# A change to a kernel

A Trainium2 kernel in raw Bass. Each change is traced through the code before it is run; then its result is given, and at the end why.

## The inputs

The reference program's inputs, by name, type and shape:

~~~text
x: float32 [4, 1024, 256]
ctx_768: float32 [4, 64, 192]
L0_xattn_Wq1: float32 [256, 1024]
L0_xattn_Wk1: float32 [256, 1024]
L0_xattn_Wv1: float32 [256, 1024]
L0_xattn_Wo1: float32 [1024, 256]
L0_xattn_bo1: float32 [256]
L0_xattn_Wq2: float32 [256, 1024]
L0_xattn_Wk2: float32 [192, 1024]
L0_xattn_Wv2: float32 [192, 1024]
L0_xattn_Wo2: float32 [1024, 256]
L0_xattn_bo2: float32 [256]
L0_xattn_Wp: float32 [256, 2048]
L0_xattn_bp: float32 [2048]
L0_xattn_W2: float32 [1024, 256]
L0_xattn_b2: float32 [256]
L0_xattn_g1: float32 [256]
L0_xattn_be1: float32 [256]
L0_xattn_g2: float32 [256]
L0_xattn_be2: float32 [256]
L0_xattn_g3: float32 [256]
L0_xattn_be3: float32 [256]
~~~

## The kernel

This version passes the check below. Parts that the changes do not touch are left out, as marked.

~~~python
from collections import namedtuple
from contextlib import ExitStack
import concourse.bass as bass
from concourse import mybir
from concourse.alu_op_type import AluOpType as ALU
F32 = mybir.dt.float32
F32R = mybir.dt.float32r
ACT = mybir.ActivationFunctionType
AX = mybir.AxisListType
PART = 128
BANK = 512
EPS = 1e-5
SEMAPHORES = """
# ... lines 14 to 18 left out
    scored attended acc_folded last_folded summed out1_product scored2 turned2 out2_product up_product down_product
    ctx_copied wq2T_in_v keys2_v ln_stats ln_agg ln_rstd ln_rows ln_negated hT_full_v hT_lo keys_changed split_lo first_queries_lo row_max max_in max_turned
    sum_totalled sum_inverted sum_inverse oT_scaled oT_hi oT_lo wo1_made_a wo1_lo wo1_stored wo1_lo_stored wo1_hi wo1_again wo1_last x1_added x2_added soft_max soft_sub soft_sum soft_inverse p2T_v gated u_lo y_added
# ... lines 22 to 28 left out
    def wait_ge(self, semaphore, value):
        if self.seen.get(semaphore.name, 0) < value:
            self.engine.wait_ge(semaphore, value)
            self.seen[semaphore.name] = value
def numbered(keys):
    return {key: i + 1 for i, key in enumerate(keys)}
def block_kernel(nc, x, ctx, Wq1, Wk1, Wv1, Wo1, bo1, Wq2, Wk2, Wv2, Wo2, bo2, Wp, bp, W2, b2,
# ... lines 36 to 47 left out
    TILES = N // PART
    CHUNKS = N // BANK
# ... lines 50 to 55 left out
    BC = PAIRS * CHUNKS
    NC = B * BC
    PRING = PAIRS + 1
    ARING = 2
    NT = B * TILES
    ROUNDS = NC * TILES
# ... lines 62 to 65 left out
    with stack:
        def sb(name, shape, dt=F32):
            return stack.enter_context(nc.sbuf_tensor(name, shape, dt))
        def ps(name, shape):
            return stack.enter_context(nc.psum_tensor(name, shape, F32))
        def overlay(*specs):
            with ExitStack() as scope:
                return [scope.enter_context(nc.sbuf_tensor(n, [PART, *shape], dt)) for n, shape, dt in specs]
        ident = sb("ident", [PART, PART])
        eps = sb("eps", [PART, 1])
        fetched = sb("fetched", [PART, B + 2])
        cols = sb("cols", [PART, 6, KT])
        bp_col = sb("bp_col", [PART, 2 * FT])
        rows = sb("rows", [PART, 3, DIM])
        xres = sb("xres", [PART, 2, TILES, DIM])
        hT = sb("hT", [PART, 2, KT, N], F32R)
        xn = sb("xn", [PART, TPC, DIM])
        stats = sb("stats", [PART, TPC, 6])
        mv1 = sb("mv1", [PART, TILES, 2])
        mv2 = sb("mv2", [PART, NT, 2])
        mv3 = sb("mv3", [PART, NT, 2])
        sd = sb("sd", [PART, NT])
        rs1 = sb("rs1", [PART, TILES])
        rs2 = sb("rs2", [PART, NT])
        rs3 = sb("rs3", [PART, NT])
        negmean = sb("negmean", [PART, TILES])
        nmax = sb("nmax", [PART, 2, TPC, CHUNKS])
        pick = sb("pick", [PART, PART], F32R)
        mask = sb("mask", [PART, TPC])
        SQUARE = 32
# ... lines 96 to 104 stand in the diff
            ("vT", [TILES, BANK], F32),
            ("acc", [ARING, 2, BANK], F32),
            ("shift", [BANK], F32R),
            ("qk1", [4 * N + BANK], F32R),
            ("sums", [2, BANK], F32),
            ("qk0", [4 * N + BANK], F32R),
            ("maxima_T", [PART], F32),
            ("raw_qk", [2, KT, PART], F32),
            ("wqk", [2, 2, 2, KT, PART], F32R),
            ("raw_v", [KT, BANK], F32),
            ("wv", [2, KT, BANK], F32R),
            ("wo1", [PAIRS, DIM], F32R))
        _, qk1_whole, _, qk0_whole = overlay(
            ("before_qk", [PRING * N + 3 * TILES * BANK + (2 * ARING + 1) * BANK], F32), ("qk1_whole", [4 * N + BANK], F32),
            ("sums_between", [2 * BANK], F32), ("qk0_whole", [4 * N + BANK], F32))
        PAIR = BANK // 2
        queries_whole = [tile[:, N:2 * N] for tile in (qk0_whole, qk1_whole)]
        keys_whole = [tile[:, 2 * N:3 * N].rearrange("p (c n) -> p c n", c=CHUNKS) for tile in (qk0_whole, qk1_whole)]
        queries1 = [tile[:, 0:2 * N].rearrange("p (w n) -> p w n", w=2) for tile in (qk0, qk1)]
        keys_lo = [tile[:, 2 * N:3 * N].rearrange("p (c n) -> p c n", c=CHUNKS) for tile in (qk0, qk1)]
        keys_hi = [tile[:, 3 * N:].rearrange("p (c n) -> p c n", c=CHUNKS) for tile in (qk0, qk1)]
        def key_part(P, w, r, jt):
            c, t = divmod(jt, TPC)
            start = t * PART if w else (t + 2) % TPC * PART
            return (keys_lo if w else keys_hi)[P % 2][r, c, start:start + PART]
        _, *places = overlay(("oT_kept", [PRING, N], F32),
                             *((f"oT_part{n}", [PAIRS, PART], F32R) for n in range(4)))
        oT_parts = (places[0:2], places[2:4])
# ... lines 133 to 136 left out
        _, wo1_in = overlay(
            ("kept_all", [(PRING + TILES) * N + TILES * BANK + (2 * ARING + 5) * BANK + 8 * N + PART
# ... lines 139 to 196 left out
        banks = {"S0a": SC[0][:, 0:BANK], "S0b": SC[0][:, BANK:], "S1a": SC[1][:, 0:BANK],
                 "S1b": SC[1][:, BANK:], "T0": FS[:, 0:BANK], "T1": FS[:, BANK:], "PV": PX[:, 0:BANK], "PJ": PX[:, BANK:]}
# ... lines 199 to 244 left out
            return ((s.ln_rows_a, TPC * rows_of_a[key]) if key in rows_of_a
                    else (s.ln_rows, TPC * rows_of_v[key]))
        def turned_by(key, k=KT - 1):
            return KT * turn_of[key] + k + 1
        def xf_loads(n):
            return n // 4 + (1 if n % 4 < CHUNKS else 0) - (1 if n >= NCH else 0)
        def weights_of(P):
            c = (P % PAIRS) * PART
            return slice(c, c + PART)
        CTX_BANKS = ("S0a", "S0b", "S1a", "S1b", "PV", "PJ")
        TURN_BANKS = ("T0", "T1", "PV", "PJ")
        WQ2_BANKS = ("PV", "PJ", "S1a", "S1b")
        def fold_banks(n):
            return CTX_BANKS[2 * n % 6], CTX_BANKS[2 * n % 6 + 1]
        PASS_BANKS = (("T0", "PV"), ("T1", "PJ"))
        PASS_PAIRS = (FS, PX)
        def next_part(C, n):
            return C, n // CHUNKS, n % CHUNKS
        def passed(C, t, half):
            return TILES * C + CHUNKS * t + half + 1
        def next_norm(b, c):
            return (1, CHUNKS * (b + 1) + c) if b + 1 < B else (2, c)
        def slot(C):
            P, c = divmod(C, CHUNKS)
            (b, n), D = divmod(C, BC), C // (4 * CHUNKS)
            jobs, between = [], []
            if n - BC + 4 in range(CHUNKS if b + 1 < B else 1):
                between += [("ln", next_norm(b, n - BC + 4), k) for k in range(KT)]
# ... lines 273 to 280 stand in the diff
                jobs += [("qk", after, 1 - c, "PV")]
            if after < B * PAIRS:
                jobs += [("qk", after, 3 - c, "PJ")]
            return jobs + [("out1", *tile, through[i % len(through)]) for i, tile in enumerate(out1_tiles(C))]
# ... lines 285 to 290 stand in the diff
        def ring_pieces(b):
            first = PAIRS * b % PRING
            m = min(PAIRS, PRING - first)
            return [(slice(first, first + m), slice(0, m))] + [(slice(0, PAIRS - m), slice(m, PAIRS))] * (m < PAIRS)
        def last_out1(i):
            return "S0a" if i == 3 else ("PJ", "PV")[(i + (i == 2)) % 2]
        def products_bank(C):
            return "S0a" if C + 3 < NC else "T0" if C + 2 < NC else "PV"
        LAST = range(3, TILES)
        def last_part(t):
            return TILES * (B - 1) + t - LAST[0] + 1
        def v_slot(D, jt):
            return jt
        @block.tensor
        def _(e):
            need = Waits(e)
            free = dict.fromkeys(banks, ((s.const, 0),))
            def bank_free(*names):
                for name in names:
                    for semaphore, value in free[name]:
                        need.wait_ge(semaphore, value)
            def turn_half(key, k, bank):
                need.wait_ge(*rows_there(key))
                need.wait_ge(s.const, 3)
                bank_free(bank)
                for j in range(TPC):
                    last = e.transpose(banks[bank][:, j * PART:(j + 1) * PART],
                                       xn[:, j, k * PART:(k + 1) * PART], ident[:, :])
                last.then_inc(s.ln_turned, 1)
                free[bank] = ((s.hT_lo, turned_by(key, k)),)
            def turn_norm(key, through=("T0", "T1")):
# ... lines 322 to 326 left out
            def rouse(n):
                need.wait_ge(s.const, 1)
                for _ in range(n):
                    e.matmul(banks["S1b"][0:DH, 0:DH], sums[:, 0, 0:DH], sums[:, 0, 0:DH], start=True, stop=True)
            def context_turn():
                for a in range(2):
                    for k, rows_k in ((0, PART), (1, CREST)):
# ... lines 334 to 339 left out
                        free[bank] = ((s.ctx_copied, 2 * a + k + 1),) + (((s.ctx_copied_a, a + 1),) if k else ())
            def context_products(g):
# ... lines 342 to 351 left out
                for n in range(4 * g, 4 * g + 4):
                    i, p = CTX_ORDER[n]
                    bank = CTX_BANKS[n % 6]
                    r = slice(n % 2 * CREST, (n % 2 + 1) * CREST)
# ... lines 356 to 358 left out
                    free[bank] = ((s.kv2_a, n + 1),)
            def turn_wq2():
                for k in range(KT):
                    for h in range(PAIRS // 4):
# ... lines 363 to 370 left out
                        free[bank] = ((s.wq2T_in_v if h else s.wq2T_in, k + 1),)
            def fold_keys(p):
# ... lines 373 to 376 left out
                for k in range(KT):
                    for head, bank in enumerate(fold_banks(p)):
                        r = slice(head * DH, (head + 1) * DH)
# ... lines 380 to 382 left out
                for semaphore, bank in zip((s.keys2_v, s.keys2_a), fold_banks(p)):
                    free[bank] = ((semaphore, p + 1),)
            def fold_values(n):
# ... lines 386 to 388 left out
                for o in range(2):
                    p = 2 * half + o
                    need.wait_ge(s.kv2_a, ctx_of[1, p])
                    for head, bank in enumerate(fold_banks(n % 2)):
                        r = slice(head * DH, (head + 1) * DH)
# ... lines 394 to 396 left out
                for head, bank in enumerate(fold_banks(n % 2)):
                    free[bank] = ((s.values2_a, 2 * n + head + 1),)
            def project_qk(P, u, bank="PJ"):
# ... lines 400 to 412 left out
                free[bank] = ((s.split_lo, keys_of[P, u]) if u < 2 else queries_rest((P, u)) if (P, u) in FIRST_QUERIES
                              else (s.queries_kept, queries_of[P, u] - len(FIRST_QUERIES)),)
            def project_v(D, jt, bank="PJ"):
# ... lines 416 to 423 left out
                free[bank] = ((s.v_copied, TILES * D + jt + 1),)
            def first_score(C, t, half, head):
                P, c = C // CHUNKS, C % CHUNKS
                bank = PASS_BANKS[head][half]
# ... lines 428 to 430 left out
                q0, r = c * BANK + t * PART, slice(head * DH, (head + 1) * DH)
# ... lines 432 to 434 left out
                last.then_inc(first_scored[head], 1)
                free[bank] = ((s.row_max, passed(C, t, half)),)
            def score(R, part, head):
                C, jt = R // TILES, R % TILES
                P, c = C // CHUNKS, C % CHUNKS
                bank, r = SC[R % 2][:, head * BANK:(head + 1) * BANK], slice(head * DH, (head + 1) * DH)
                fresh = jt % TPC < 2
                if part < len(TERMS):
                    need.wait_ge(s.queries_hi, queries_of[P, 2 + c])
                    need.wait_ge(*queries_rest((P, 2 + c)))
                    need.wait_ge(s.split_hi, keys_of[P, jt // TPC])
                    need.wait_ge(s.split_lo, keys_of[P, jt // TPC])
                    if part == 0:
                        bank_free(f"S{R % 2}" + "ab"[head])
                    h, w = TERMS[part]
                    last = e.matmul(bank, key_part(P, h, r, jt), queries1[P % 2][r, w, c * BANK:(c + 1) * BANK],
                                    start=(fresh and part == 0), stop=(not fresh and part == len(TERMS) - 1),
                                    skip_group_check=not fresh)
                elif fresh:
                    need.wait_ge(s.shift_in, C + 1)
                    need.wait_ge(s.const, 8)
                    last = e.matmul(bank, pick[r, :], shift[r, :], start=False, stop=True)
                if part == len(TERMS) - (0 if fresh else 1):
                    last.then_inc(s.scored, 1)
                    free[f"S{R % 2}" + "ab"[head]] = ((s.exponential, R + 1),)
            def attend(R):
                C, jt = R // TILES, R % TILES
                D, p = C // (4 * CHUNKS), C // CHUNKS % 4
                need.wait_ge(s.v_copied, TILES * D + jt + 1)
                need.wait_ge(s.exponential, R + 1)
                bank = products_bank(C)
                if jt == 0:
                    bank_free(bank)
                for head in range(2):
                    c0 = p * PART + head * DH
                    last = e.matmul(banks[bank][head * DH:(head + 1) * DH, :], vT[:, v_slot(D, jt), c0:c0 + DH],
                                    pT[:, jt, head, :], start=(jt == 0), stop=(jt == TILES - 1))
# ... lines 472 to 485 stand in the diff
                bank_free(bank)
                for p in range(PAIRS):
                    last = e.matmul(banks[bank][:, 0:DIM], oT[:, (PAIRS * b + p) % PRING, t * PART:(t + 1) * PART],
                                    wo1_in[:, p, :], start=(p == 0), stop=(p == PAIRS - 1))
                last.then_inc(s.out1_product, 1)
                free[bank] = ((s.x1_added, TILES * b + t + 1),)
            def out1_last(t, bank):
                b, parts = B - 1, (oT_last_hi, oT_last_lo)
                need.wait_ge(s.wo1_last, 32)
                need.wait_ge(s.oT_hi, last_part(t))
                bank_free(bank)
                for i, (o, w) in enumerate(TERMS):
                    need.wait_ge(s.oT_lo, last_part(t) if o else 0)
                    for p in range(PAIRS):
                        last = e.matmul(banks[bank][:, 0:DIM], parts[o][:, p, :], wo1_last[:, w, p, :],
                                        start=(i == p == 0), stop=(i == 2 and p == PAIRS - 1))
                last.then_inc(s.out1_product, 1)
                free[bank] = ((s.x1_added, TILES * b + t + 1),)
            def out1(b, t, bank):
                weights = (wo1_hi, wo1[:, :, :].rearrange("p q n -> p (q n)"))
                need.wait_ge(s.wo1_hi, 16 * (b + 1))
                need.wait_ge(s.wo1_lo, 4)
                need.wait_ge(s.oT_hi, TILES * b + t + 1)
                bank_free(bank)
                for i, (o, w) in enumerate(TERMS):
                    need.wait_ge(s.oT_lo, TILES * b + t + 1 if o else 0)
                    for p in range(PAIRS):
# ... lines 513 to 516 left out
                free[bank] = ((s.x1_added, TILES * b + t + 1),)
            def whole_array(jobs):
                for job in jobs:
# ... lines 520 to 523 left out
                    elif job[0] == "sum":
                        sum_quads(*job[1:])
# ... lines 526 to 529 left out
            def score2(i):
# ... lines 531 to 546 left out
                free[f"S{i % 2}a"] = ((s.exp2_first, i + 1),)
                free[f"S{i % 2}b"] = ((s.soft_sub, i + 1),)
            def turn2(i):
                for half in range(2):
# ... lines 551 to 558 left out
                    free[bank] = ((s.p2T_v, 2 * i + half + 1),)
            def out2(i):
                bank, j = ("PJ", "PV")[i % 2], i // TILES
# ... lines 562 to 573 left out
                free[bank] = ((s.x2_added, i + 1),)
            def ffn_up(c, f, halves=(1, 0)):
                i = c * FT + f
                q, o = f * 4 // FT, f % (FT // 4) * PART
                for which in halves:
# ... lines 579 to 588 left out
                    free[bank] = ((s.gelu if which else s.gated, i + 1),)
            def ffn_down(c, j):
                bank = ("PV", "PJ")[j % 2]
# ... lines 592 to 597 left out
                        last = e.matmul(banks[bank][:, 0:DIM], uT[c % 2][:, o, f, j * PART:(j + 1) * PART],
                                        w2[:, h, f, :], start=(i == f == 0), stop=(i == 2 and f == FT - 1))
                last.then_inc(s.down_product, 1)
                free[bank] = ((s.y_added, TPC * c + j + 1),)
            rouse(10)
            context_turn()
            rouse(4)
            for g in range(4):
                context_products(g)
                if g == 2:
                    turn_norm((1, 0))
            turn_wq2()
            turn_half((1, 1), 0, "T0")
            for p in range(PAIRS):
                if p == 5:
                    turn_half((1, 1), 1, "T1")
                fold_keys(p)
            for u, bank in zip((0, 2, 1), CTX_BANKS):
                project_qk(0, u, bank)
            for n in range(PAIRS // 2 * (B // 2)):
                fold_values(n)
                for head in range(2):
                    first_score(*next_part(0, n), head)
            for i in range(TILES):
                project_v(0, i, ("S0a", "S0b", "S1a", "S1b")[i % 4])
            project_qk(0, 3, "PJ")
            project_qk(1, 0, "S1a")
            project_qk(1, 2, "S1b")
# ... lines 626 to 632 stand in the diff
                    if C + 1 < NC:
                        for head in range(2):
                            first_score(*next_part(C + 1, jt), head)
                for jt in range(TILES):
                    attend(TILES * C + jt)
                whole_array(slot(C))
            for i in range(NT + 3):
                if i == NT + 2:
                    ffn_up(0, 0, (1,))
                if i >= NT:
                    out2(i - 3)
                if 0 <= i - 2 < NT:
                    turn2(i - 2)
                if i < NT:
                    score2(i)
                if i % TPC in (2, 3) and i // TPC + 1 < NCH:
                    turn_half((2, i // TPC + 1), i % TPC - 2, ("PJ", "PV")[i % 2])
                if 3 <= i < NT:
                    out2(i - 3)
                if i in LAST:
                    out1_last(i, last_out1(i))
# ... lines 654 to 660 stand in the diff
                for f in range(FT):
                    if c < NCH:
                        ffn_up(c, f, (1, 0) if c or f else (0,))
                    if f == 5 and c + 1 < NCH:
                        turn_norm((3, c + 1))
                    if c and f % 2 == 1:
                        ffn_down(c - 1, f // 2)
        @block.vector
        def _(e):
            need = Waits(e)
            def ln_stats(src, mv_of, key):
                n, slot = stat_of[key], stat_of[key] % TPC
                need.wait_ge(s.ln_agg, n - TPC if n > TPC else 0)
                e.bn_stats(stats[:, slot, :], src).then_inc(s.ln_stats, 1)
                need.wait_ge(s.ln_stats, n)
                e.bn_aggr(mv_of, stats[:, slot, :]).then_inc(s.ln_agg, 1)
            def stats1(b, t):
                if b == 0 and t < TPC:
                    need.wait_ge(s.x_first_loaded, 16)
                else:
                    need.wait_ge(x_loaded[b % 2], 16 * (b // 2 + 1))
                ln_stats(xres[:, b % 2, t, :], mv1[:, t, :], (1, TILES * b + t))
            def ln_inverse(rs, root):
                need.wait_ge(s.ln_root, root_of[root])
                e.reciprocal(rs, sd[:, 0:rs.shape[-1]]).then_inc(s.ln_rstd, 1)
            def negate_means(mv, b):
                need.wait_ge(s.ln_turned, KT * CHUNKS * b)
                e.tensor_scalar(negmean[:, :], mv, -1.0, None, ALU.mult).then_inc(s.ln_negated, 1)
# ... lines 689 to 706 left out
            def turn_half(key, k, bank):
                hi, lo = (hT[:, w, k, key[1] % 2 * BANK:(key[1] % 2 + 1) * BANK] for w in range(2))
                need.wait_ge(s.hT_hi, turned_by(key, k))
                if (key, k) in full_v:
                    need.wait_ge(s.cols_loaded, 64)
                    which = key[0] - 1
                    e.tensor_scalar(banks[bank], banks[bank], cols[:, 2 * which, k:k + 1],
                                    cols[:, 2 * which + 1, k:k + 1], ALU.mult, ALU.add).then_inc(s.hT_full_v, 1)
# ... lines 715 to 718 left out
            def turn_norm(key, through=("T0", "T1")):
# ... lines 720 to 750 left out
                                ALU.subtract).then_inc(s.split_lo, 1)
            def split_first_queries(P, u, bank):
                span = slice((u - 2) * BANK, (u - 1) * BANK)
                need.wait_ge(s.queries_hi, queries_of[P, u])
                hi, lo = (queries1[P % 2][:, w, span] for w in range(2))
                e.scalar_tensor_tensor(lo, banks[bank], SCALE, hi.bitcast(F32), ALU.mult, ALU.subtract
                                       ).then_inc(s.first_queries_lo, 1)
            def split_qk(P, u, bank="PJ"):
                (change_keys if u < 2 else split_first_queries)(P, u, bank)
            def row_max(C, t, half):
                need.wait_ge(s.max_in, C)
                for head in range(2):
                    need.wait_ge(first_scored[head], passed(C, t, half))
                e.tensor_reduce(nmax[:, :, t, half], PASS_PAIRS[half][:, :].rearrange("p (h n) -> p h n", h=2), AX.X, ALU.max,
                                negate=True).then_inc(s.row_max, 1)
            def gather_max(C):
                need.wait_ge(s.row_max, passed(C, TPC - 1, CHUNKS - 1))
                need.wait_ge(s.max_turned, C)
                need.wait_ge(s.maxima_zeroed, 1)
                e.tensor_reduce(maxima[:, :, 0:TPC], nmax[:, :, :, :], AX.X, ALU.min).then_inc(s.max_in, 1)
            def turn_max(C):
                need.wait_ge(s.max_in, C + 1)
                need.wait_ge(s.const, 8)
                need.wait_ge(s.shift_in, C)
                for head in range(2):
                    for q in range(0, PART, SQUARE):
                        last = e.transpose(maxima_T[head * DH:head * DH + SQUARE, q:q + SQUARE],
                                           maxima[q:q + SQUARE, head, :])
# ... lines 779 to 805 stand in the diff
                e.tensor_tensor(lo, wo1_in[:, 2 * q:2 * q + 2, :], hi.bitcast(F32), ALU.subtract).then_inc(s.wo1_lo, 1)
            def out1(b, t, bank="PJ"):
                need.wait_ge(s.out1_product, TILES * b + t + 1)
                need.wait_ge(s.bias_added, bias_of[1, TILES * b + t])
                e.tensor_tensor(xres[:, b % 2, t, :], banks[bank][:, 0:DIM], xres[:, b % 2, t, :], ALU.add
                                ).then_inc(s.x1_added, 1)
                need.wait_ge(s.x1_added, TILES * b + t + 1)
                ln_stats(xres[:, b % 2, t, :], mv2[:, TILES * b + t, :], (2, TILES * b + t))
            def whole_array(jobs):
                for job in jobs:
                    if job[0] == "qk" and job[2] < 2:
                        change_keys(*job[1:])
                    elif job[0] == "sum":
                        invert_sums(*job[1:])
                    elif job[0] == "out1":
                        out1(*job[1:])
                    elif job[0] == "ln":
                        turn_half(*job[1:])
            def split_keys(k, half):
                hi, lo = (keys_hl[0][:, w, k, half * BANK:(half + 1) * BANK] for w in range(2))
                need.wait_ge(s.keys2_hi, k + 1)
                last = e.tensor_tensor(lo, lo.bitcast(F32), hi.bitcast(F32), ALU.subtract)
                if half:
                    last.then_inc(s.keys2_lo_v, 1)
            def soften2(i):
                P3 = probs[i % 3][:, :].rearrange("p (h m) -> p h m", h=HEADS)
                need.wait_ge(s.exp2, i + 1)
                e.tensor_reduce(lsum2[:, i % 2, HA:], P3[:, HA:], AX.X, ALU.add).then_inc(s.soft_sum, 1)
                need.wait_ge(s.soft_sum, i + 1)
                need.wait_ge(s.scaled2, max(i - 1, 0))
                e.reciprocal(rsum2[:, i % 2, :], lsum2[:, i % 2, :]).then_inc(s.soft_inverse, 1)
            def exponential2(i):
# ... lines 838 to 844 left out
                e.tensor_reduce(nm, s3, AX.X, ALU.max, negate=True).then_inc(s.soft_max, 1)
                if i % TPC in (2, 3) and i // TPC + 1 < NCH:
                    turn_half((2, i // TPC + 1), i % TPC - 2, ("PJ", "PV")[i % 2])
                need.wait_ge(s.soft_max, i + 1)
                need.wait_ge(s.turned2, 2 * (i - 2) if i >= 3 else 0)
                need.wait_ge(s.shift_in, NC)
                e.tensor_tensor(P3[:, HB:], s3[:, HB:], nm[:, HB:].unsqueeze(2).to_broadcast([PART, HB, M]), ALU.add
                                ).then_inc(s.soft_sub, 1)
            def turn2(i):
                need.wait_ge(s.attended, ROUNDS)
                need.wait_ge(s.acc_folded, NC)
# ... lines 856 to 860 left out
            def out2(i):
# ... lines 862 to 864 left out
                e.tensor_tensor(rows_of, banks[("PJ", "PV")[i % 2]][:, 0:DIM], rows_of, ALU.add
# ... lines 866 to 868 left out
            def ffn_up(c, f):
# ... lines 870 to 874 left out
                e.scalar_tensor_tensor(u_full[:, i % 3, :], banks[("S0b", "S1b")[f % 2]], bp_col[:, f:f + 1],
                                       gate[:, i % 4, :], ALU.add, ALU.mult).then_inc(s.gated, 1)
# ... lines 877 to 881 left out
            def ffn_down(c, j):
                need.wait_ge(s.down_product, TPC * c + j + 1)
                need.wait_ge(s.bias3_added, c + 1)
                e.tensor_tensor(xf[:, c % 4, j, :], banks[("PV", "PJ")[j % 2]][:, 0:DIM], xf[:, c % 4, j, :],
                                ALU.add).then_inc(s.y_added, 1)
# ... lines 887 to 893 left out
            turn_half((1, 0), 0, "T0")
# ... lines 895 to 897 left out
            for p in range(PAIRS):
                fold_keys(p)
                if p == 1:
                    turn_half((1, 0), 1, "T1")
# ... lines 902 to 908 left out
            split_qk(0, 3, "PJ")
            split_qk(1, 0, "S1a")
            split_qk(1, 2, "S1b")
            for C in range(NC):
                b, n = divmod(C, BC)
                if C + 1 < NC:
                    for i in range(TILES):
                        row_max(*next_part(C + 1, i))
                    gather_max(C + 1)
                    turn_max(C + 1)
                if C + 1 < NC:
                    fold_last(C)
                if C == NC - 1:
                    split_keys(0, 0)
                    split_keys(0, 1)
                    split_keys(1, 0)
                if 1 <= C <= 4:
                    split_wo1(C - 1)
                if C:
                    fold_sums(C - 1)
                if b + 1 < B and 5 <= n < 5 + TILES // 2:
                    stats1(b + 1, 2 * (n - 5))
                    stats1(b + 1, 2 * (n - 5) + 1)
                if n == BC - 6:
                    if b + 1 < B:
                        ln_inverse(rs1[:, :], (1, b + 1))
                        negate_means(mv1[:, :, 0], b + 1)
                    else:
                        ln_inverse(rs2[:, 0:NT - TILES], (2, 0))
# ... lines 938 to 944 stand in the diff
                    fold_last(NC - 1)
                    fold_sums(NC - 1)
                if 0 <= i - 1 < NT:
                    soften2(i - 1)
                if i >= NT:
                    out2(i - 3)
                if 0 <= i - 2 < NT:
                    turn2(i - 2)
                if i < NT:
                    exponential2(i)
                if 3 <= i < NT:
                    out2(i - 3)
                if i in (TPC + 1, 2 * TPC + 1):
                    c = i // TPC + 1
                    ln_inverse(rs2[:, NT - TILES + i - TPC - 1:NT - TILES + i - 1], (2, B - 3 + c))
                    norm2(c, range(TPC))
# ... lines 961 to 967 stand in the diff
                    ln_inverse(rs3[:, 0:NT - TILES], (3, 0))
                if i in (NT - 2, NT - 1):
                    norm3(0, (2 * (i - NT + 2), 2 * (i - NT + 2) + 1))
                if i == NT:
                    turn_norm((3, 0), ("S0a", "S0b"))
            ln_inverse(rs3[:, NT - TILES:], (3, 1))
            for c in range(NCH + 1):
                for f in range(FT):
                    if c < NCH:
                        ffn_up(c, f)
                    if f == 3 and c + 1 < NCH:
                        norm3(c + 1)
                    if f == 5 and c + 1 < NCH:
                        turn_norm((3, c + 1))
                    if c and f % 2 == 1:
                        ffn_down(c - 1, f // 2)
        @block.scalar
        def _(e):
            need = Waits(e)
            def ln_root(var, root, stat):
                need.wait_ge(s.ln_agg, stat_of[stat])
                need.wait_ge(s.const, 4)
                need.wait_ge(s.ln_rstd, root_of[root] - 1)
                e.activation(sd[:, 0:var.shape[-1]], var, ACT.Sqrt, bias=eps[:, 0:1]).then_inc(s.ln_root, 1)
            def norm_rows(key, src, rs, t0):
                need.wait_ge(s.ln_negated, key[1] // CHUNKS if key[0] == 1 else B)
                need.wait_ge(s.ln_rstd, root_of[key[0], key[1] // CHUNKS])
                need.wait_ge(s.ln_turned, KT * turn_of[key])
# ... lines 996 to 1037 left out
            def turn_norm(key, through=("T0", "T1")):
# ... lines 1039 to 1062 left out
            def fold_values(n):
# ... lines 1064 to 1066 left out
                for head, bank in enumerate(fold_banks(n % 2)):
                    e.copy(values2[:, b2, 2 * half:2 * half + 2, head, :],
                           banks[bank].rearrange("p (o n) -> p o n", o=2)).then_inc(s.values2_a, 1)
            def split_qk(P, u, bank="PJ"):
# ... lines 1071 to 1073 left out
                if u >= 2:
                    span = slice((u - 2) * BANK, (u - 1) * BANK)
# ... lines 1076 to 1087 left out
            def round_queries(P, u):
                span = slice((u - 2) * BANK, (u - 1) * BANK)
                need.wait_ge(s.queries_kept, queries_of[P, u] - len(FIRST_QUERIES))
                e.copy(queries1[P % 2][:, 0, span], queries_whole[P % 2][:, span]).then_inc(s.queries_hi, 1)
            def copy_v(D, jt, bank="PJ"):
# ... lines 1093 to 1098 left out
            def exponential(R):
# ... lines 1100 to 1102 left out
                if R >= TILES:
                    need.wait_ge(s.attended, R - TILES + 1)
                    need.wait_ge(s.probs_added, ADDS * (R // TILES - 1) + min(max(jt, 1), ADDS))
                    if jt == TILES - 1:
                        need.wait_ge(s.last_folded, R // TILES)
                e.activation(pT[:, jt].rearrange("p h n -> p (h n)"), SC[R % 2][:, :], ACT.Exp
# ... lines 1109 to 1131 left out
            def split_oT(C, b, t):
                j = t % TPC
                need.wait_ge(s.oT_scaled, BC * (b + 1) - (1 if t < TPC else 0))
# ... lines 1135 to 1142 left out
            def split_last(t):
                b = B - 1
                need.wait_ge(s.oT_scaled, BC * B - (1 if t < TPC else 0))
                need.wait_ge(s.out1_product, TILES * b + (t if t > LAST[0] else 0))
                need.wait_ge(s.acc_folded, NC)
# ... lines 1148 to 1150 left out
            def whole_array(jobs):
                for job in jobs:
# ... lines 1153 to 1168 left out
            def exponential2(i):
# ... lines 1170 to 1175 left out
                need.wait_ge(s.shift_in, NC)
# ... lines 1177 to 1205 left out
            for n in range(2 * PAIRS):
# ... lines 1207 to 1209 left out
                if n == 11:
                    turn_half((1, 0), 0, "T0")
                    ln_root(mv1[:, TPC:, 1], (1, B), (1, TILES - 1))
            turn_wq2()
            turn_half((1, 0), 1, "T1")
            for p in range(PAIRS):
                if p == 2:
                    turn_half((1, 1), 0, "T0")
                if p == 6:
                    turn_half((1, 1), 1, "T1")
# ... lines 1220 to 1229 left out
            split_qk(0, 3, "PJ")
            split_qk(1, 0, "S1a")
            split_qk(1, 2, "S1b")
            for C in range(NC):
# ... lines 1234 to 1245 left out
                if C == NC - 2:
# ... lines 1247 to 1252 left out
                if C + 1 < NC:
# ... lines 1254 to 1260 left out
            for i in range(NT + 3):
                if 0 <= i - 2 < NT:
                    turn2(i - 2)
                if i % TPC in (2, 3) and i // TPC + 1 < NCH:
                    turn_half((2, i // TPC + 1), i % TPC - 2, ("PJ", "PV")[i % 2])
# ... lines 1266 to 1288 left out
        def _(e):
# ... lines 1290 to 1308 left out
            def add_bias1(i):
                b, t0 = i // CHUNKS, i % CHUNKS * TPC
                for t in range(t0, t0 + TPC):
                    need.wait_ge(*rows_there((1, i)))
                    need.wait_ge(s.rows_loaded, 48)
                    e.tensor_tensor(xres[:, b % 2, t, :], xres[:, b % 2, t, :], rows[:, 0, :], ALU.add
                                    ).then_inc(s.bias_added, 1)
            def add_bias2(i, slots):
                for j in slots:
                    need.wait_ge(*rows_there((2, i)))
                    e.tensor_tensor(xf[:, i % 4, j, :], xf[:, i % 4, j, :], rows[:, 1, :], ALU.add
                                    ).then_inc(s.bias_added, 1)
            def add_bias3(i):
                need.wait_ge(*rows_there((3, i)))
                need.wait_ge(s.rows_loaded, 48)
                e.tensor_tensor(xf[:, i % 4], xf[:, i % 4], rows[:, 2:3, :].to_broadcast([PART, TPC, DIM]), ALU.add
                                ).then_inc(s.bias3_added, 1)
            def split_queries(P, u):
                span = slice((u - 2) * BANK, (u - 1) * BANK)
                need.wait_ge(s.queries_hi, queries_of[P, u])
                e.tensor_tensor(queries1[P % 2][:, 1, span], queries_whole[P % 2][:, span],
                                queries1[P % 2][:, 0, span].bitcast(F32), ALU.subtract).then_inc(s.queries_lo, 1)
            def add_probs(R):
                C, jt = R // TILES, R % TILES
                total = acc[:, C % ARING]
                need.wait_ge(s.exponential, R + 1)
                if jt == 1:
                    need.wait_ge(s.acc_folded, C - ARING + 1 if C >= ARING else 0)
                    e.tensor_tensor(total, pT[:, jt - 1], pT[:, jt], ALU.add).then_inc(s.probs_added, 1)
                else:
                    need.wait_ge(s.probs_added, ADDS * C + jt - 1)
# ... lines 1340 to 1346 stand in the diff
                j = t % TPC
                hi, lo = oT_parts[t % 2]
                need.wait_ge(s.oT_hi, TILES * b + t + 1)
                if j < 2:
                    need.wait_ge(s.attended, TILES * C + 2 * j + 2)
                    need.wait_ge(s.probs_added, ADDS * C + 2 * j + 1)
                else:
                    need.wait_ge(s.out1_product, TILES * b + t - 1)
                for there, pairs in ring_pieces(b):
                    last = e.tensor_tensor(lo[:, pairs, :], oT[:, there, t * PART:(t + 1) * PART],
                                           hi[:, pairs, :].bitcast(F32), ALU.subtract)
                last.then_inc(s.oT_lo, 1)
            def split_last(t):
                b = B - 1
                need.wait_ge(s.oT_hi, last_part(t))
                need.wait_ge(s.out1_product, TILES * b + (t if t > LAST[0] else 0))
                need.wait_ge(s.acc_folded, NC)
                for there, pairs in ring_pieces(b):
                    last = e.tensor_tensor(oT_last_lo[:, pairs, :], oT[:, there, t * PART:(t + 1) * PART],
                                           oT_last_hi[:, pairs, :].bitcast(F32), ALU.subtract)
                last.then_inc(s.oT_lo, 1)
            def scale2(i):
                P3 = probs[i % 3][:, :].rearrange("p (h m) -> p h m", h=HEADS)
                need.wait_ge(s.soft_inverse, i + 1)
                e.tensor_tensor(P3, P3, rsum2[:, i % 2, :].unsqueeze(2).to_broadcast([PART, HEADS, M]), ALU.mult
                                ).then_inc(s.scaled2, 1)
            def split_keys(j, k, half):
                hi, lo = (keys_hl[j % 2][:, w, k, half * BANK:(half + 1) * BANK] for w in range(2))
# ... lines 1375 to 1382 left out
            def split_ffn(n):
# ... lines 1384 to 1386 left out
                if n % 2:
                    part = slice(q * f4, (q + 1) * f4)
# ... lines 1389 to 1392 left out
            e.memset(sums[:, 0, 0:DH], 1.0).then_inc(s.const, 1)
# ... lines 1394 to 1404 left out
            e.tensor_tensor(mask[:, :], ident[:, 0:TPC], ident[:, DH:DH + TPC], ALU.add).then_inc(s.mask_made, 1)
            e.memset(maxima[:, :, :], 0.0).then_inc(s.maxima_zeroed, 1)
            e.tensor_tensor(quads[:, 0:SQUARE], ident[:, 0:SQUARE], ident[:, SQUARE:2 * SQUARE], ALU.add
                            ).then_inc(s.quads_made, 1)
            for q in (2, 3):
                need.wait_ge(s.quads_made, q - 1)
                e.tensor_tensor(quads[:, 0:SQUARE], quads[:, 0:SQUARE], ident[:, q * SQUARE:(q + 1) * SQUARE], ALU.add
                                ).then_inc(s.quads_made, 1)
            need.wait_ge(s.quads_made, 3)
            e.tensor_copy(quads[:, SQUARE:].rearrange("p (q n) -> p q n", n=SQUARE),
                          quads[:, 0:SQUARE].unsqueeze(1).to_broadcast([PART, 3, SQUARE])).then_inc(s.quads_made, 1)
# ... lines 1416 to 1422 left out
            for C in range(NC):
# ... lines 1424 to 1432 left out
                for jt in range(1, TILES):
# ... lines 1434 to 1438 left out
                    if C == NC - 1 and jt in (2, 4):
# ... lines 1440 to 1442 left out
            for i in range(NT + 3):
                if i == 3:
                    scale_oT(NC - 1)
# ... lines 1446 to 1463 left out
        def _(e):
# ... lines 1465 to 1467 left out
            def load_x_first(c):
                t = slice(c * TPC, (c + 1) * TPC)
# ... lines 1470 to 1498 left out
            def load_values2(j):
# ... lines 1500 to 1502 left out
                for head in range(2):
                    e.dma_start(values[j % 2][1][head * DH:(head + 1) * DH, :, :].bitcast(F32),
                                values2_dram[half * M:(half + 1) * M, b2, :, head, :]).then_inc(s.values2_loaded, 16)
# ... lines 1506 to 1512 left out
            for i, w in enumerate((Wk2, Wv2)):
                for half in range(2):
                    part = slice(half * INNER // 2, (half + 1) * INNER // 2)
                    rest = slice(half * INNER // 4, (half + 1) * INNER // 4)
# ... lines 1517 to 1532 left out
            for i, v in enumerate((bo1, bo2, b2)):
                e.dma_start(rows[:, i, :], v.rearrange("(a n) -> a n", a=1).to_broadcast([PART, DIM])
# ... lines 1535 to 1584 left out
            need.wait_ge(s.shift_in, NC)
# ... lines 1586 to 1588 left out
            for w, parts in enumerate((wo1_dram, wo1_lo_dram)):
                e.dma_start(wo1_last[:, w].bitcast(F32).rearrange("p q n -> p (q n)"), parts).then_inc(s.wo1_last, 16)
            need.wait_ge(s.probs_added, ADDS * NC)
            need.wait_ge(s.last_folded, NC)
# ... lines 1593 to 1613 left out
            for i in range(NCH):
                b, t0 = ORDER[FORDER[i] // CHUNKS], FORDER[i] % CHUNKS * TPC
                pieces = [slice(0, TPC)] if i + 1 < NCH else [slice(j, j + 1) for j in range(TPC)]
# ... lines 1617 to 1647 left out
~~~

## The check

Each version is built for the chip and then run in the instruction-level simulator with its race detector on. The run must end, and the outputs must be finite and agree with the reference within bounds. A version can fail by a data race, a semaphore race, a deadlock, NaN or inf, wrong values, a read of memory that it has not written, or a refusal by the build. The simulator fills memory that was never written with NaN and refuses most reads of bytes that still belong to an earlier tile. The race detector takes semaphore waits and drains, with what follows from them, as order. Queue order serves between TensorE's matmuls and transposes, except in the row-tile case below; on another engine it does not order a compute instruction's write after an earlier compute instruction's read, whatever the distance. It also counts as data races, when nothing orders them, two engines on one PSUM bank and 32-partition quadrant, reads included; two matmuls from different row tiles of one tiling mode into one bank and quadrant; and two Pool instructions in which different Q7 cores both read or both write the same 16 partitions, the cores being counted from each operand's start partition. A wait on an engine's compute instruction covers its earlier compute instructions. Most reads of SBUF or PSUM bytes last written under another tensor's name are refused, padding included.

## Change 1, to the kernel above

~~~diff
--- before.py
+++ after.py
@@ -96,9 +96,9 @@
         maxima = sb("maxima", [PART, 2, SQUARE])
         QB = BANK // SQUARE
         quads = sb("quads", [PART, PART])
-        folded = sb("folded", [PART, 3, 2 * QB])
-        totals = sb("totals", [PART, 2 * QB])
-        rsum = sb("rsum", [PART, QB])
+        folded = sb("folded", [PART, 2, CHUNKS, 2 * QB])
+        totals = sb("totals", [PART, CHUNKS, 2 * QB])
+        rsum = sb("rsum", [PART, CHUNKS, QB])
         (oT, pT, vT, acc, shift, qk1, sums, qk0, maxima_T, raw_qk, wqk, raw_v, wv, wo1) = overlay(
             ("oT", [PRING, N], F32),
             ("pT", [TILES, 2, BANK], F32),
@@ -273,8 +273,8 @@
             if C % (4 * CHUNKS) == 4 * CHUNKS - 1 and D + 1 < GROUPS:
                 between += [("v", D + 1, jt) for jt in range(TILES)]
             through = ("S1b", "S0b", "S1a")
-            if 1 <= C < NC - 1:
-                jobs += [("sum", C - 1, "T1")]
+            if C and c == 0:
+                jobs += [("sum", range(C - CHUNKS, C), "T1")]
             jobs += [(*job, through[i % len(through)]) for i, job in enumerate(between)]
             after = P + 1 + c
             if after < B * PAIRS:
@@ -285,6 +285,8 @@
         def queries_unit(C):
             P, c = divmod(C, CHUNKS)
             return [(P + 1 + c, 3 - c)] if C >= 0 and P + 1 + c < B * PAIRS else []
+        def sum_of(C):
+            return C // CHUNKS + 1 if C < NC - CHUNKS else NC // CHUNKS + C % CHUNKS
         def out1_tiles(C):
             b, n = divmod(C, BC)
             return [(b - 1, TPC * (n - 1) + t) for t in range(TPC)] if b and n in (1, 2) else []
@@ -472,14 +474,15 @@
                 last.then_inc(s.attended, 1)
                 if jt == TILES - 1:
                     free[bank] = ((s.oT_written, C + 1),)
-            def sum_quads(C, bank):
-                need.wait_ge(s.acc_folded, C + 1)
-                need.wait_ge(s.last_folded, C + 1)
+            def sum_quads(chunks, bank):
+                first, n = chunks[0] % CHUNKS, len(chunks)
+                need.wait_ge(s.acc_folded, chunks[-1] + 1)
+                need.wait_ge(s.last_folded, chunks[-1] + 1)
                 need.wait_ge(s.quads_made, 4)
                 bank_free(bank)
-                both = folded[:, 0:2] if C % 2 == 0 else folded[:, 0:3:2]
-                e.matmul(banks[bank][:, 0:4 * QB], quads[:, :], both, start=True, stop=True).then_inc(s.summed, 1)
-                free[bank] = ((s.sum_totalled, C + 1),)
+                e.matmul(banks[bank][:, 0:n * 4 * QB], quads[:, :], folded[:, :, first:first + n, :], start=True, stop=True
+                         ).then_inc(s.summed, 1)
+                free[bank] = ((s.sum_totalled, sum_of(chunks[0])),)
             def out1_whole(b, t, bank):
                 need.wait_ge(s.oT_scaled, BC * (b + 1) - (1 if t < TPC else 0))
                 need.wait_ge(s.wo1_again, 16)
@@ -626,7 +629,7 @@
             for C in range(NC):
                 for jt in range(TILES):
                     if C == NC - 1 and jt == TILES - 2:
-                        sum_quads(C - 1, "T0")
+                        sum_quads([C - 1], "T0")
                     for part in range(len(TERMS) + (jt % TPC < 2)):
                         for head in range(2):
                             score(TILES * C + jt, part, head)
@@ -654,7 +657,7 @@
                 elif i < TILES:
                     out1_whole(B - 1, i, last_out1(i))
                 if i == 1:
-                    sum_quads(NC - 1, "PJ")
+                    sum_quads([NC - 1], "PJ")
                 if i == NT:
                     turn_norm((3, 0), ("S0a", "S0b"))
             for c in range(NCH + 1):
@@ -779,27 +782,30 @@
                 last.then_inc(s.max_turned, 1)
             def fold_last(C):
                 need.wait_ge(s.exponential, TILES * (C + 1))
-                need.wait_ge(s.summed, C - 1 if C > 1 else 0)
-                e.tensor_reduce(folded[:, 1 + C % 2], pT[:, TILES - 1].rearrange("p h (b n) -> p (h b) n", n=SQUARE), AX.X,
+                need.wait_ge(s.summed, sum_of(C - CHUNKS) if C >= CHUNKS else 0)
+                e.tensor_reduce(folded[:, 1, C % CHUNKS], pT[:, TILES - 1].rearrange("p h (b n) -> p (h b) n", n=SQUARE), AX.X,
                                 ALU.add, apply_transpose=True).then_inc(s.last_folded, 1)
             def fold_sums(C):
                 need.wait_ge(s.probs_added, ADDS * (C + 1))
-                need.wait_ge(s.summed, C)
-                e.tensor_reduce(folded[:, 0], acc[:, C % ARING].rearrange("p h (b n) -> p (h b) n", n=SQUARE), AX.X, ALU.add,
+                need.wait_ge(s.summed, sum_of(C - CHUNKS) if C >= CHUNKS else 0)
+                e.tensor_reduce(folded[:, 0, C % CHUNKS], acc[:, C % ARING].rearrange("p h (b n) -> p (h b) n", n=SQUARE), AX.X, ALU.add,
                                 apply_transpose=True).then_inc(s.acc_folded, 1)
-            def invert_sums(C, bank):
-                need.wait_ge(s.summed, C + 1)
-                e.tensor_reduce(totals[:, :], banks[bank][:, 0:4 * QB].rearrange("p (w q) -> p q w", w=2), AX.X, ALU.add
+            def invert_sums(chunks, bank):
+                first, n = chunks[0] % CHUNKS, len(chunks)
+                need.wait_ge(s.summed, sum_of(chunks[0]))
+                e.tensor_reduce(totals[:, 0:n, :].rearrange("p c q -> p (c q)"),
+                                banks[bank][:, 0:n * 4 * QB].rearrange("p (w q) -> p q w", w=2), AX.X, ALU.add
                                 ).then_inc(s.sum_totalled, 1)
-                need.wait_ge(s.sum_totalled, C + 1)
+                need.wait_ge(s.sum_totalled, sum_of(chunks[0]))
                 for head in range(2):
                     r = slice(head * DH, (head + 1) * DH)
-                    last = e.reciprocal(rsum[r, :], totals[r, head * QB:(head + 1) * QB])
+                    last = e.reciprocal(rsum[r, 0:n, :], totals[r, 0:n, head * QB:(head + 1) * QB])
                 last.then_inc(s.sum_inverted, 1)
-                need.wait_ge(s.sum_inverted, C + 1)
-                need.wait_ge(s.oT_scaled, max(C - 1, 0))
-                e.transpose(sums[:, C % 2, :].rearrange("p (b n) -> p b n", n=SQUARE),
-                            rsum[:, :].unsqueeze(2).to_broadcast([PART, QB, SQUARE])).then_inc(s.sum_inverse, 1)
+                need.wait_ge(s.sum_inverted, sum_of(chunks[0]))
+                need.wait_ge(s.oT_scaled, max(chunks[-1] - 1, 0))
+                e.transpose(sums[:, first:first + n, :].rearrange("p c (b n) -> p (c b) n", n=SQUARE),
+                            rsum[:, 0:n, :].rearrange("p c q -> p (c q)").unsqueeze(2).to_broadcast(
+                                [PART, n * QB, SQUARE])).then_inc(s.sum_inverse, 1)
             def split_wo1(q):
                 hi, lo = (w[:, 2 * q:2 * q + 2, :] for w in (wo1_made, wo1))
                 need.wait_ge(s.wo1_made_a, q + 1)
@@ -938,7 +944,7 @@
                         negate_means(mv2[:, TILES * ORDER[0]:TILES * (ORDER[0] + 1), 0], b + 1)
                 if C == NC - 1:
                     split_keys(1, 1)
-                    invert_sums(C - 1, "T0")
+                    invert_sums([C - 1], "T0")
                 whole_array(slot(C))
             for i in range(NT + 3):
                 if i == 1:
@@ -961,7 +967,7 @@
                 if i < TILES:
                     out1(B - 1, i, last_out1(i))
                 if i == 1:
-                    invert_sums(NC - 1, "PJ")
+                    invert_sums([NC - 1], "PJ")
                 if i % TPC in (0, 1) and 2 * CHUNKS <= i // TPC + 1 < NCH:
                     norm2(i // TPC + 1, (2 * (i % TPC), 2 * (i % TPC) + 1))
                 if i == NT - 4:
@@ -1340,7 +1346,7 @@
                     e.tensor_tensor(total, total, pT[:, jt], ALU.add).then_inc(s.probs_added, 1)
             def scale_oT(C):
                 there = oT[:, C // CHUNKS % PRING, C % CHUNKS * BANK:(C % CHUNKS + 1) * BANK]
-                need.wait_ge(s.sum_inverse, C + 1)
+                need.wait_ge(s.sum_inverse, sum_of(C))
                 need.wait_ge(s.oT_written, C + 1)
                 e.tensor_tensor(there, there, sums[:, C % 2, :], ALU.mult).then_inc(s.oT_scaled, 1)
             def split_oT(C, b, t):
~~~

### Trace

**Step 1. The hunks, in order.**
- Hunk 1: `folded` goes from [128, 3, 2*QB] to [128, 2, CHUNKS, 2*QB], `totals` from [128, 2*QB] to [128, CHUNKS, 2*QB], `rsum` from [128, QB] to [128, CHUNKS, QB].
- Hunk 2: `slot(C)` issues one "sum" job for `range(C - CHUNKS, C)` on T1 when `C and c == 0`, in place of one job per chunk.
- Hunk 3: the new `sum_of(C)` maps a chunk to the count of its sum.
- Hunk 4: `sum_quads(chunks, bank)` waits for both folds of the last chunk and writes n*64 columns.
- Hunks 5 and 6: the TensorE calls become `[C - 1]` on T0 and `[NC - 1]` on PJ.
- Hunk 7: `fold_last`, `fold_sums` and `invert_sums` get new slots and new waits on `s.summed`, `s.sum_totalled`, `s.sum_inverted`, `s.oT_scaled`.
- Hunks 8 and 9: the VectorE calls become lists.
- Hunk 10: `scale_oT` waits on `sum_inverse` at `sum_of(C)`.

**Step 2. Constants.** BANK = 512 and SQUARE = 32, so QB = 16. `PASS_BANKS[head][half]` has two halves, `half` is `n % CHUNKS`, and `sums` is [2, BANK], so CHUNKS = 2. TPC = 4 and TILES = 8. PAIRS is 8: `wo1` is split in four groups of two pairs and oT parts hold PAIRS. BC = 16 and NC = 16*B. The added space is 128 + 128 + 64 = 320 bytes per partition. The total cannot be formed from the printed lines, and the growth is small.

**Step 3. Does `sum_of` agree with the number of sums?** `slot` issues pairs at C = 2, 4, ..., NC-2, covering (0,1), (2,3), ..., (NC-4, NC-3). Their counts are 1 to NC/2 - 1, and `C // CHUNKS + 1` gives 1 for chunks 0 and 1, and NC/2 - 1 for NC-4 and NC-3. Then `[NC-2]` is number NC/2 and `[NC-1]` is NC/2 + 1, which `NC // CHUNKS + C % CHUNKS` gives. The numbering is consistent.

**Step 4. Shapes and layout.** For n = 2, the moving operand `folded[:, :, 0:2, :]` is [128, 2, 2, 32] = 128 columns, and the output is `bank[:, 0:128]`, in order (w, chunk, 32). `"p (w q) -> p q w", w=2` gives q = 64 and reduces the acc part with the last-probability part, matching `totals[:, 0:2, :]` flattened. The reciprocal takes [64, 2, 16] into [64, 2, 16] at the same start partitions. The transpose writes `sums` as [128, 32, 32] from a broadcast of the same shape: block (chunk, b) lands at `sums[:, chunk, b*32:]`. For n = 1 with first = 1, `folded[:, :, 1:2, :]` is two runs of 32, `rsum[:, 0:1]` is used, and `sums[:, 1:2]` is written, which `scale_oT` reads as `C % 2`. The values are right. 128 fp32 columns are 512 bytes, within one bank.

**Step 5. `sums` reuse.** Could the pair (2,3) overwrite `sums[:, 0:2]` before chunks 0 and 1 are scaled? `need.wait_ge(s.oT_scaled, max(chunks[-1] - 1, 0))` is 2 for chunks[-1] = 3, which is both scalings. For `[NC-2]` the wait is NC-3, covering chunk NC-4, the last user of slot 0. For `[NC-1]` it is NC-2, covering NC-3. That line closes the question.

**Step 6. Folds, first trips.** `fold_last(0)` and `fold_last(1)` have no wait on `summed` (value 0). VectorE's iteration 0 does `fold_last(0)`. Iteration 1 does `fold_last(1)`, then `fold_sums(0)`, so `last_folded` = 2 and `acc_folded` = 1. `slot(1)` has c = 1, so it holds no sum job on either engine; before the change it held the sum of chunk 0, which made `summed` 1.

**Step 7. VectorE iteration 2.** The printed loop order is: `row_max` eight times, `gather_max(3)`, `turn_max(3)`, then `if C + 1 < NC: fold_last(C)`, then `split_wo1(1)`, then `if C: fold_sums(C - 1)`, and `whole_array(slot(2))` last. `fold_last(2)` has `need.wait_ge(s.summed, sum_of(C - CHUNKS) if C >= CHUNKS else 0)`, which is `sum_of(0)` = 1. VectorE has emitted no earlier wait on `summed` above 0, so `Waits` does not drop this one.

Who raises `summed` to 1? Only `sum_quads` increments it. Its first call is in TensorE's `slot(2)`, `chunks = range(0, 2)`. It carries `need.wait_ge(s.acc_folded, chunks[-1] + 1)`, which is 2. The second `acc_folded` increment is `fold_sums(1)`, since `fold_sums(C - 1)` at C = 2 is the only place that issues it. It stands behind `fold_last(2)` on VectorE.

**Step 8. Can anything break the ring?** VectorE's `fold_last(2)` needs `summed` 1. TensorE's `sum_quads` needs `acc_folded` 2. `fold_sums(1)` needs the VectorE queue to get past `fold_last(2)`. VectorE is strict FIFO by the Trainium skill's PSUM page, and the wait stands in its instruction stream, so nothing behind it starts. The fold calls in VectorE's loop are all printed, and the two outside it are for NC-1. The special TensorE call `sum_quads([C - 1], "T0")` comes only at C = NC-1. The cycle closes on every schedule. In the old code the value was C - 1 = 1 for C = 2, met by `slot(1)`'s sum, which needed only `acc_folded` 1.

**Step 9. Is the stall reached?** Chunk 2's scores and exponentials do not need `fold_last(2)`: for R in chunk 2, `exponential` needs `last_folded` 2, already there. TensorE then attends chunk 2 and stops at `slot(2)`'s sum, while VectorE stops at `fold_last(2)`.

**Step 10. The other places.** `fold_sums(2)` waits for `summed` 1 in iteration 3, after `slot(2)` in queue order, which would be harmless alone. Odd chunks are harmless too: `fold_last(3)` waits for 1, due in `slot(2)`. Every even C from 2 up to NC-2 repeats the ring. `scale_oT(0)` now comes due only after the sum in `slot(2)`; its call site is left out, and it could at most add another stall. `free[bank]` uses `sum_totalled` at `sum_of(chunks[0])`, matching the VectorE increments. No race shows before the stall.

**Step 11. Weighing.** The layout, counts and `sums` reuse hold. The certain fault is the wait in `fold_last(2)`, asking for a sum whose input `fold_sums(1)` is queued behind it on the same engine. A build refusal of the wider operands is unlikely, as partitions come from dim 0 and sizes are small. The forecast is a deadlock in chunk 2.

Verdict before the run: it deadlocks (chance of passing: 3 in 100).

### Result

The version deadlocked.

~~~text
DeadlockException: Deadlock detected!
simulate(): machine quiescent with 16 timeline(s) still parked — deadlock:
  Core 0: PE waits for DVE, DVE waits for PE.
  Core 0: PE is stuck at I-744 (EventSemaphore, just before k
~~~

## Trying a fix

Steps 7 and 8 found this: PE waits for DVE is the sum in `slot(2)` needing `fold_sums(1)`; DVE waits for PE is `fold_last(2)` in front of it. I-744 cannot be placed, as the message is cut. The repair must issue `fold_sums(C - 1)` before `fold_last(C)`.

~~~diff
--- before.py
+++ after.py
@@ -923,4 +923,6 @@
                     gather_max(C + 1)
                     turn_max(C + 1)
+                if C:
+                    fold_sums(C - 1)
                 if C + 1 < NC:
                     fold_last(C)
@@ -931,6 +933,4 @@
                 if 1 <= C <= 4:
                     split_wo1(C - 1)
-                if C:
-                    fold_sums(C - 1)
                 if b + 1 < B and 5 <= n < 5 + TILES // 2:
                     stats1(b + 1, 2 * (n - 5))
~~~

With `fold_sums(1)` in front, `acc_folded` reaches 2, TensorE finishes attending chunk 2 and its sum raises `summed` to 1, which releases `fold_last(2)`. Every later even chunk follows the same way. No wait is loosened and no space is added. The risk is the left-out call of `scale_oT`: if Pool scales a chunk before the adds that the paired sum needs, a second ring shows. Chance of passing: 77 in 100.

The patched version passed the check.

The pass confirms that moving `fold_sums(C - 1)` up breaks the ring; the patched version was not run on a chip. It cures the fault and loosens no wait. "The repair must issue" is too strong: more planes for the last folds, with the wait of `fold_last` set back to match, could also break the ring. Given up is an overlap: at even C from 2, `fold_last(C)` and the VectorE work behind it wait for the sum in `slot(C)`. The risk about `scale_oT` was a guess at left-out lines.

## Why change 1 failed

The deciding rule is from the code: each engine's waits stand in its own instruction order, so a wait must not need work queued behind it. The Trainium skill's page on hangs lists unsatisfiable semaphore waits as a cause. Before the change, the sum of chunk 0 in `slot(1)` needed one fold of each kind, both issued ahead of `fold_last(2)`, and `folded[:, 1 + C % 2]` gave the last folds alternating planes. A chip would hang too (not run).

The trace in hindsight. The forecast was right. Steps 7 and 8 decided it. The counts recompute, including 320 added bytes, NC/2 - 1 paired sums and the ring at every even C from 2 to NC-2. One slip, in step 8: the old sum "needed only `acc_folded` 1"; it also waited for `last_folded` 1 (C + 1 with C = 0), already met, so the conclusion stands. Step 10 on `scale_oT(0)`, "it could at most add another stall", rested on a left-out call site; the patched version keeps those lines and passes, which settles it, as it does the layout of step 4 and the `sums` reuse of step 5.

To carry over. When several per-chunk jobs are merged into one later job, recompute every wait on its semaphore at the first merged trip, and check that no input of the job is produced behind that wait, whether directly on the same engine or through a chain of waits on other engines.
